# A change to a kernel

A Trainium2 kernel in raw Bass. Each change is traced through the code before it is run; then its result is given, and at the end why.

## The inputs

From the reference program:

~~~python
kernel_name = 'mk_gnn_ffn_d2_gnn_r8_9b8a14'
~~~

The reference program's inputs, by name, type and shape:

~~~text
x: float32 [1250, 512]
src: int32 [40000]
dst: int32 [40000]
L0_gnn_Ws_self: float32 [3, 512, 512]
L0_gnn_Ws_neigh: float32 [3, 512, 512]
L0_gnn_bs: float32 [3, 512]
L0_ffn_gate_w: float32 [16, 512]
L0_ffn_expert_bias: float32 [16]
L0_ffn_shared_gate_up: float32 [1024, 512]
L0_ffn_shared_down: float32 [512, 512]
L0_ffn_expert_gate_up: float32 [16, 1024, 512]
L0_ffn_expert_down: float32 [16, 512, 512]
L1_gnn_norm1_g: float32 [512]
L1_gnn_norm1_b: float32 [512]
L1_gnn_norm2_g: float32 [512]
L1_gnn_norm2_b: float32 [512]
L1_gnn_W_conv: float32 [512, 512]
L1_gnn_b_conv: float32 [512]
L1_gnn_Wq: float32 [512, 512]
L1_gnn_Wk: float32 [512, 512]
L1_gnn_Wv: float32 [512, 512]
L1_gnn_Wo: float32 [512, 512]
L1_gnn_proj: float32 [256, 64]
L1_ffn_input_patterns: float32 [256, 512]
L1_ffn_process_input_weights: float32 [1024, 256]
L1_ffn_process_values: float32 [1024, 256]
L1_ffn_output_input_weights: float32 [256, 256]
L1_ffn_output_patterns: float32 [256, 512]
~~~

## The kernel

This version passes the check below. Parts that the changes do not touch are left out, as marked.

~~~python
from contextlib import ExitStack
import concourse.bass as bass
import concourse.mybir as mybir
F32 = mybir.dt.float32
F32R = mybir.dt.float32r
BF16 = mybir.dt.bfloat16
FP16 = mybir.dt.float16
I32 = mybir.dt.int32
U32 = mybir.dt.uint32
ALU = mybir.AluOpType
ACT = mybir.ActivationFunctionType
AX = mybir.AxisListType
N_TOK, D = 1250, 512
TP = 125
NT = N_TOK // TP
KD = D // 128
# ... lines 17 to 43 left out
HEADS, DH, M_FEAT, N_DENSE = 8, 64, 256, 256
DENSE_TILES = -(-N_DENSE // TP)
# ... lines 46 to 55 left out
    def up(self):
        self.n += 1
        return 1
def build(nc, a):
    with ExitStack() as ctx:
        def sb(name, shape, dt=F32):
            return ctx.enter_context(nc.sbuf_tensor("sb_" + name, shape, dt))[:]
        def sem(name):
            return ctx.enter_context(nc.semaphore(name))
# ... lines 65 to 68 left out
        x_res = sb("x_res", [TP, NT, D])
        A_ROW = 1260
        a_reg = sb("a_reg", [128, NT * A_ROW])
        adj = a_reg[0:TP].rearrange("p (s n) -> p s n", s=NT)
        adj_hi = a_reg[0:TP].bitcast(BF16).rearrange("p (s n h) -> p s n h", s=NT, h=2)[:, :, :, 1]
        htok, htok_r = sb_twice("htok", [TP, NT, D])
# ... lines 75 to 79 left out
        w_reg, w_reg_r = sb_twice("w_reg", [128, 2, 6 * 1024])
        w_conv_flat = w_conv.rearrange("p k n -> p (k n)")
        blk = sb("blk", [128, 3584])
        ident = sb("ident", [128, 128])
        inv_deg = sb("inv_deg", [TP, NT])
        stats = sb("stats", [TP, NT, 6])
        whole_f = stats.rearrange("p t s -> p (t s)")[:, 0:N_EXP]
        mv = sb("mv", [TP, NT, 2])
        rstd = sb("rstd", [TP, NT])
        eps = sb("eps", [128, 1])
# ... lines 90 to 110 left out
        before = sb("before", [TP, TP], BF16)
# ... lines 112 to 119 left out
        psum = ctx.enter_context(nc.psum_tensor("psum", [128, 8, 512], F32))
# ... lines 121 to 197 left out
        tab_i = blk[0:1, 3230:3230 + TAB].bitcast(I32)
        shared_steps = [(o, w, f) for o, w in TOK_CHUNKS for f in range(KD)]
        xg = blk[:, 0:512]
        xgT = blk[:, 512:1024].rearrange("p (k n) -> p k n", k=KD)
        hid = blk[:, 1024:1536]
        hidT = blk[:, 1536:2048].rearrange("p (k n) -> p k n", k=KD)
        silg = blk[:, 2048:2560].rearrange("p (h n) -> p h n", h=2)
        y_blk = blk[:, 2560:3072]
        idx_all = blk[:, 3072:3072 + UNITS - PER_BLOCK + 1].bitcast(I32)
        idx = blk[:, 3228:3229].bitcast(I32)
        LAST_SLOT = 2
        a_slots = (1, 0)
        def expert_slot(slot):
            return w_reg[:, slot, :] if slot < LAST_SLOT else hT_conv[:, 0:6 * 1024]
        def expert_views(slot):
            w = expert_slot(slot)
            return (w[:, 0:W_UP].rearrange("p (k n) -> p k n", k=KD),
                    w[:, W_UP:].rearrange("p (k n) -> p k n", k=KD))
# ... lines 216 to 226 stand in the diff
        qf = w_reg[:, 0, 4096:5120].rearrange("p (r t m) -> p r t m", r=2, t=2)
        kf = w_reg[:, 0, 5120:6144].rearrange("p (r t m) -> p r t m", r=2, t=2)
        qfT = w_reg[:, 1, 1040:1552].rearrange("p (m n) -> p m n", m=2)
        conv_lo_rows = [w_reg_r[0:TP, 1, 1552 + i * D:1552 + (i + 1) * D] for i in range(NT - 2)] + [
            sil_r.rearrange("p h n -> p (h n)")[0:TP, 0:D], z_last]
        conv_ring = [hT_conv_r[0:TP, n * HALF_T * TP:(n + 1) * HALF_T * TP] for n in range(4)]
        v_ext = w_reg[:, 1, 0:1040].rearrange("p (t h d) -> p t h d", t=2, h=HEADS)
        attnT = w_reg[:, 0, 4096:6096].rearrange("p (k n) -> p k n", k=KD)
        sq = [w_reg[:, 1, 2576 + n * 1024:3600 + n * 1024].rearrange("p (f n) -> p f n", f=KD) for n in range(2)]
        h_attn = w_reg[0:TP, 0, 2048:4096].rearrange("p (t d) -> p t d", d=D)
        diag = s3[:, 0:32].rearrange("p (q t h) -> p q t h", q=2, t=2)
        k_max = s3[:, 32:40]
        k_max8, k_diag = s3[0:HEADS, 40:41], s3[0:HEADS, 41:49]
        ones8 = s3[0:HEADS, 49:177]
        k_bias = s3[:, 180:196].rearrange("p (t h) -> p t h", t=2)
        q_max = s3[:, 196:212].rearrange("p (t h) -> p t h", t=2)
        q_bias = s3[:, 212:228].rearrange("p (t h) -> p t h", t=2)
        rden = s3[:, 228:244].rearrange("p (t h) -> p t h", t=2)
# ... lines 245 to 251 stand in the diff
        w_pv = w_conv_flat.rearrange("p (k n) -> p k n", n=D_PV)
        w_oi_flat = z_reg[:, 2500:3012]
        w_oi_r = w_oi_flat.rearrange("p (k n) -> p k n", k=2)
        w_pi = w_reg[:, 0, 2048:4096].rearrange("p (k n) -> p k n", k=2)
        w_ip = w_reg[:, 0, 4096:5120].rearrange("p (k n) -> p k n", k=KD)
        w_op = w_reg[:, 0, 5120:6144].rearrange("p (k n) -> p k n", k=2)
        actsT = z_reg[:, 0:2 * N_TOK].rearrange("p (k n) -> p k n", k=2)
        acts = a_reg[0:TP, 0:NT * N_PROC].rearrange("p (t n) -> p t n", n=N_PROC)
        wexp = [a_reg[0:TP, 10240:11264], a_reg[0:TP, 11264:12288], htok_flat[:, 4096:5120]]
# ... lines 261 to 268 left out
        ch = blk[0:TP, 0:400]
# ... lines 270 to 275 left out
        bad_i = blk[0:1, 400:400 + NT].bitcast(I32)
        ones_col = blk[0:TP, 420:421]
        top_s = blk[0:TP, 424:432]
        ld_edges, ld_x, ld_w0, ld_w1, ld_router = (sem("ld_" + n) for n in ("edges", "x", "w0", "w1", "router"))
        ld_shared_up, ld_shared_down = (sem("ld_shared_" + n) for n in ("up", "down"))
        ld_up = [sem(f"ld_slot{n}_up") for n in range(3)]
        ld_down = [sem(f"ld_slot{n}_down") for n in range(3)]
        ld_wconv, ld_qkv, ld_wo, ld_proj, ld_norms, ld_last, ld_values = (
            sem("ld_" + n) for n in ("wconv", "qkv", "wo", "proj", "norms", "last", "values"))
        rows_stored = [sem(f"rows_stored{n}") for n in range(4)]
        list_zeroed, outs_filled, list_scattered = (sem(n) for n in ("list_zeroed", "outs_filled", "list_scattered"))
        ld_take = [sem(f"ld_take{r}") for r in range(NT)]
        out_stored = sem("out_stored")
        v_own, g_own = (sem(n) for n in ("vector_own", "pool_own"))
        edge_pool, edge_vec, dst_turned, runs_spread = (
            sem(n) for n in ("edge_pool", "edge_vec", "dst_turned", "runs_spread"))
        IDENT, IOTAS, WIN_IOTA, TURNS, A_ZERO = 2, 4, 5, 7, 8
        CONSTS, DST_F, NEG_LO, KEY0, REACH, KEY = 5, 6, 7, 8, 11, 13
        lo_squared, lo_ready, hot_ready, adj_mm, adj_added = (
            sem(n) for n in ("lo_squared", "lo_ready", "hot_ready", "adj_mm", "adj_added"))
        adj_whole, above_seen, flag_mm, flag_ready = (
            sem(n) for n in ("adj_whole", "above_seen", "flag_mm", "flag_ready"))
        deg_mm, deg_in, deg_turned, self_in, bias_added = (
            sem(n) for n in ("deg_mm", "deg_in", "deg_turned", "self_in", "bias_added"))
        ln_moments, ln_std, ln_out = (sem(n) for n in ("ln_moments", "ln_std", "ln_out"))
        turned, hT_in = sem("turned"), sem("hT_in")
        z_mm, z_hi, z_lo = (sem(n) for n in ("z_mm", "z_hi", "z_lo"))
        counts_in, half_mm = (sem(n) for n in ("counts_in", "half_mm"))
        self_mm, neigh_mm, self_added, node_sum, x_gnn = (
            sem(n) for n in ("self_mm", "neigh_mm", "self_added", "node_sum", "x_gnn"))
        route_pool, route_pe, route_act, route_vec = (sem("route_" + n) for n in ("pool", "pe", "act", "vec"))
# ... lines 307 to 310 left out
        gate_mm, up_mm, sil_ready, hid_s_ready, down_mm, x_shared = (
            sem(n) for n in ("gate_mm", "up_mm", "sil_ready", "hid_s_ready", "down_mm", "x_shared"))
        s_pass, s_idx, s_col, s_row, s_out = (
            sem(n) for n in ("gather_may_go", "idx_in", "idx_column", "rows_in", "block_out"))
        s_xt, s_xe, s_gu, s_sil, s_hid, s_ht, s_he, s_dn, s_y = (sem(n) for n in (
            "x_turned", "x_copied", "gate_up", "silu", "hidden", "hid_turned", "hid_copied", "down", "block_y"))
        slot_free, stored, experts_over, take_added = (
            sem(n) for n in ("slot_free", "blocks_stored", "experts_over", "take_added"))
        qkv_mm, qk_in, v_in, sq_ready = (sem(n) for n in ("qkv_mm", "qk_in", "v_in", "sq_ready"))
        prep_pe, prep_vec, bn_var, bn_std, xn_ready = (
            sem(n) for n in ("prep_pe", "prep_vec", "bn_var", "bn_std", "xn_ready"))
        XN_COEF = KD + 1
        DIAG_MM, KM_MM, KMAX_TURNED, K_BIAS_MM = 1, 9, 10, 11
        MEAN_W, HALF, V_ONES, DIAG, KM_READ, K_MAX8, K_DIAG, K_BIAS = 1, 4, 5, 6, 14, 15, 17, 19
        head_pe, head_vec, head_act = (sem("head_" + n) for n in ("pe", "vec", "act"))
# ... lines 326 to 336 stand in the diff
            sem(n) for n in ("thr_guess", "thr_refined", "thr_final", "counted_a", "counted_b", "counted_c"))
        neg_ready, bad_ready, bad_mm, bad_in, exp_ready = (
            sem(n) for n in ("neg_ready", "bad_ready", "bad_mm", "bad_in", "exp_ready"))
        weighed, w_inv_ready, w_turned, wT_in, agg_mm, agg_in = (
            sem(n) for n in ("weighed", "w_inv_ready", "w_turned", "wT_in", "agg_mm", "agg_in"))
# ... lines 342 to 347 stand in the diff
            return ins
        def tile(i):
            return slice(i * TP, (i + 1) * TP)
        def vec_moments(e, n, i):
            e.bn_stats(stats[:, i, :], x_res[:, i, :]).then_inc(v_own, v.up())
            e.wait_ge(v_own, v.n)
            e.bn_aggr(mv[:, i, :], stats[:, i, :]).then_inc(ln_moments, 1)
        def act_std(e, n, i):
            e.wait_ge(ln_moments, n * NT + i + 1)
            e.activation(rstd[:, i:i + 1], mv[:, i, 1:2], ACT.Sqrt, bias=eps[0:TP, :]).then_inc(ln_std, 1)
        def vec_rstd(e, n, i):
            e.wait_ge(ln_std, n * NT + i + 1)
            e.reciprocal(rstd[:, i:i + 1], rstd[:, i:i + 1]).then_inc(v_own, v.up())
            rstd_step[i] = v.n
        def vec_normed(e, n, i, out):
            e.wait_ge(v_own, rstd_step[i])
            e.tensor_scalar(out, x_res[:, i, :], mv[:, i, 0:1], rstd[:, i:i + 1],
                            ALU.subtract, ALU.mult).then_inc(ln_out, 1)
        def pe_turn(e, src, b):
            for k in range(KD):
                ins = e.transpose(psum[:, b, k * TP:(k + 1) * TP], src[:, k * 128:(k + 1) * 128], ident[0:TP, 0:TP])
            ins.then_inc(turned, 1)
        def act_turned(e, i, b, func=None):
            view = psum[:, b, 0:KD * TP].rearrange("p (k n) -> p k n", k=KD)
            if func is None:
                e.copy(hT[:, :, tile(i)], view).then_inc(hT_in, 1)
            else:
                e.activation(hT[:, :, tile(i)], view, func).then_inc(hT_in, 1)
# ... lines 376 to 386 left out
        def of_tiles(t, s, first=0, last=NT):
            return [first + t - s] if 0 <= t - s < last - first else []
        v, g_ = Count(), Count()
        rstd_step = {}
        Z_BEFORE, SUMS_IN_TURNS = 4, 6
# ... lines 392 to 429 left out
        def sync(e):
            e.dma_start(src_i, a["src"]).then_inc(ld_edges, 16)
            e.dma_start(dst_i, a["dst"]).then_inc(ld_edges, 16)
            e.dma_start(x_res[0:112], x_dram[0:112]).then_inc(ld_x, 16)
            e.dma_start(x_res[112:TP], x_dram[112:TP]).then_inc(ld_x, 16)
            e.dma_start(blk[0:TP, 0:N_GNN * D], a["L0_gnn_bs"].partition_broadcast(TP)).then_inc(ld_w0, 16)
            e.dma_start(w_flat[:, 0:2 * KD * D], a["w_gnn"][:, 0:2 * KD * D]).then_inc(ld_w0, 16)
            e.dma_start(w_flat[:, 2 * KD * D:], a["w_gnn"][:, 2 * KD * D:]).then_inc(ld_w1, 16)
            e.dma_start(gate_w.rearrange("p k n -> p (k n)"), a["L0_ffn_gate_w"]).then_inc(ld_router, 16)
            e.dma_start(bias16, a["L0_ffn_expert_bias"].partition_broadcast(TP)).then_inc(ld_router, 16)
            e.wait_ge(z_lo, 3 * NT)
            e.dma_start(w_reg[:, 0, 0:W_UP], a["w_shared"][:, 0:W_UP]).then_inc(ld_shared_up, 16)
            e.dma_start(w_reg[:, 0, W_UP:], a["w_shared"][:, W_UP:]).then_inc(ld_shared_down, 16)
            for i in range(NT):
                e.wait_ge(ln_out, NT + i + 1)
# ... lines 445 to 469 left out
            e.dma_start(w_reg[:, 1, :], a["w_qkv"]).then_inc(ld_qkv, 16)
# ... lines 471 to 473 left out
                e.dma_start(projT[h * 64:h * 64 + 64, :], a["projT"]).then_inc(ld_proj, 16)
            e.dma_start(n1[:, 0, :], a["L1_gnn_norm1_g"]).then_inc(ld_proj, 16)
            e.dma_start(n1[:, 1, :], a["L1_gnn_norm1_b"]).then_inc(ld_proj, 16)
# ... lines 477 to 485 stand in the diff
            e.wait_ge(neigh_mm, 4 * NT)
            e.dma_start(w_oi_flat, a["w_oi"]).then_inc(ld_values, 16)
            for i in range(NT):
                e.wait_ge(x_last, i + 1)
                e.dma_start(o_dram[i], x_res[:, i, :]).then_inc(out_stored, 16)
# ... lines 491 to 510 left out
        def gpsimd(e):
            e.memset(ident, 0.0).then_inc(edge_pool, 1)
# ... lines 513 to 524 left out
            e.memset(a_reg[:, A_ROW * NT // 2:], 0.0).then_inc(edge_pool, 1)
# ... lines 526 to 566 left out
            total = block_at(e, end)
            e.wait_ge(s_xt, total + 1)
            e.sem_inc(s_pass, 1)
            pool_gather(e, total, DUMMY, UNIT)
            e.wait_ge(stored, 1)
# ... lines 572 to 584 stand in the diff
                   allow_small_or_imprecise_dtypes=True).then_inc(chosen_pool, 1)
            for i in range(NT):
                e.wait_ge(thr_final, i + 1)
                if i >= 2:
# ... lines 589 to 593 left out
        def act_z_hi(e, l, i, b):
            e.wait_ge(z_mm, l * NT + i + 1)
            e.copy(z_hi_rows[i], psum[0:TP, b, :]).then_inc(z_hi, 1)
        def act_counts(e, l, i):
            for h in range(2):
                n = 2 * i + h
                before_it = n - (3 if l < N_GNN else 4)
                if before_it >= 0:
                    e.wait_ge(neigh_mm if before_it % 2 else half_mm, l * NT + before_it // 2 + 1)
                elif n == 0 and l > 0:
                    e.wait_ge(neigh_mm, l * NT)
                e.copy(counts_at(l, n), adj[:, h * HALF_T:(h + 1) * HALF_T, tile(i)]).then_inc(counts_in, 1)
        def act_self(e, i):
            e.wait_ge(self_mm, i + 1)
            e.copy(self_view(i), psum[0:TP, 5, 0:KD * TP].rearrange("p (k n) -> p k n", k=KD)).then_inc(self_in, 1)
            e.copy(self_tail[:, i, :], psum[0:TP, 5, KD * TP:D]).then_inc(self_in, 1)
# ... lines 610 to 615 left out
        def act_copy_rows(e, g):
            e.wait_ge(s_xt, g + 2)
            e.copy(xgT.rearrange("p k n -> p (k n)"), psum[:, 0, :]).then_inc(s_xe, 1)
        def act_block(e, g, unit):
# ... lines 620 to 625 left out
            e.copy(y_blk, psum[:, 5, :]).then_inc(s_y, 1)
            e.wait_ge(s_y, g + 2)
            e.dma_start(outs_dram[bass.ds(unit_of(e, unit) * UNIT, SLOTS), :], y_blk).then_inc(s_out, 16)
        def act_unit(e, g, unit):
# ... lines 630 to 634 left out
            e.copy(y_blk[:, 0:128], psum[:, 5, 0:128]).then_inc(s_y, 1)
# ... lines 636 to 644 left out
        def act_exp(e, i):
# ... lines 646 to 648 left out
            e.activation(wexp[i % 3], acts[:, i, :], ACT.Exp, bias=neg_max[:, i:i + 1]).then_inc(exp_ready, 1)
        def act_bad(e, i):
            e.wait_ge(bad_mm, i + 1)
            e.copy(bad_i[:, i:i + 1], psum[0:1, 0, 0:1]).then_inc(bad_in, 1)
        def act_count_below(e, i):
# ... lines 654 to 656 left out
            e.activation(junk[:, 0, :], below[:, i % 2, :], ACT.Identity, accum_out=cnt[:, i:i + 1]).then_inc(counted_c, 1)
        def act_projected(e, n):
            if n < 4:
                e.wait_ge(qkv_mm, n + 1)
                e.mul(qk[n // 2][:, 2 * (n % 2):2 * (n % 2) + 2, :].rearrange("p f n -> p (f n)"),
                      psum[:, n, :], scale).then_inc(qk_in, 1)
# ... lines 663 to 666 left out
        def act_head_features(e, h):
            r, bk, bq = h % 2, 2 * (h % 2), 2 * (h % 2) + 1
            e.wait_ge(head_pe, PER_HEAD_PE * h + K_MM)
            e.wait_ge(prep_vec, K_BIAS)
            if h >= 2:
                e.wait_ge(head_pe, PER_HEAD_PE * (h - 2) + KV_MM)
            for s in range(2):
                e.activation(kf[:, r, s, :], psum[:, bk, s * 256:(s + 1) * 256], ACT.Exp,
                             bias=k_bias[:, s, h:h + 1]).then_inc(head_act, 1)
# ... lines 676 to 678 left out
            for s in range(2):
                e.activation(qf[:, r, s, :], psum[:, bq, s * 256:(s + 1) * 256], ACT.Exp,
                             bias=q_bias[:, s, h:h + 1]).then_inc(head_act, 1)
# ... lines 682 to 686 left out
        def scalar(e):
            e.wait_ge(edge_vec, NEG_LO)
            e.wait_ge(edge_pool, IOTAS)
            for t in range(STEPS):
                if t < STATIC_RUNS:
                    if t >= 2:
                        e.wait_ge(lo_ready, t - 1)
                    for j in range(3):
                        c = RUN * t + j
                        e.activation(sq_lo[t % 2][:, j, :], neg_iota, ACT.Square, bias=neg_lo[:, c:c + 1],
                                     scale=-1.0).then_inc(lo_squared, 1)
                if 1 <= t <= STATIC_RUNS:
# ... lines 699 to 702 left out
                    e.activation(hot_lo[r % 2][:, 0:3, :], sq_lo[r % 2], ACT.Relu, bias=1.0,
                                 scale=-1.0).then_inc(lo_ready, 1)
# ... lines 705 to 722 left out
            for n, (o, w) in enumerate(TOK_CHUNKS):
                e.wait_ge(deg_mm, 1)
                e.copy(deg_row[:, o:o + w], psum[0:1, n, 0:w]).then_inc(deg_in, 1)
# ... lines 726 to 746 left out
            e.dma_start(outs_dram[FILL_FROM:, :].rearrange("(b p) d -> p b d", p=SLOTS),
                        zero_rows.unsqueeze(1).to_broadcast([128, (N_SLOTS - FILL_FROM) // SLOTS, D])).then_inc(outs_filled, 16)
            e.wait_ge(x_gnn, NT)
            for c, (o, w) in enumerate(TOK_CHUNKS):
                e.wait_ge(route_pe, c + 1)
                e.copy(logits_t[:, o:o + w], psum[0:N_EXP, c % 2, 0:w]).then_inc(route_act, 1)
# ... lines 753 to 773 left out
            total = block_at(e, end)
            e.wait_ge(s_out, total * 16 + 16)
            e.sem_inc(stored, 1)
            for t in range(NT + 2):
                for i in of_tiles(t, 0):
                    act_std(e, 2, i)
                if t == NT:
                    e.wait_ge(qk_in, 4)
                    for n in range(2):
                        e.square(sq[n], qk[n]).then_inc(sq_ready, 1)
# ... lines 784 to 786 left out
                for n in of_tiles(t, DENSE_TILES + 1, 0, 6):
                    act_projected(e, n)
            e.wait_ge(bn_var, KD)
            e.activation(bsc, bmv[:, :, 1], ACT.Sqrt, bias=eps).then_inc(bn_std, 1)
            e.wait_ge(bn_var, XN_COEF)
            for k in range(2, KD):
                e.activation(hT[:, k, :], hT[:, k, :], ACT.Identity, bias=bsh[:, k:k + 1],
                             scale=bsc[:, k:k + 1]).then_inc(xn_ready, 1)
# ... lines 795 to 808 left out
            for i in range(SUMS_IN_TURNS + 1, NT - 1):
                act_counts(e, 3, i)
            e.wait_ge(head_pe, PER_HEAD_PE * HEADS)
            for i in range(4):
# ... lines 813 to 830 stand in the diff
                e.activation(actsT[:, n % 2, o:o + w], psum[:, n, 0:w], ACT.Gelu).then_inc(ia_in, 1)
            e.wait_ge(x_two, NT + 1)
            for t in range(NT + 2):
# ... lines 834 to 856 left out
            for t in range(EARLY, NT + 5):
# ... lines 858 to 864 left out
                for i in of_tiles(t, 4):
# ... lines 866 to 868 left out
                    e.copy(aggT[:, i % 2], psum[:, 4, 0:2 * TP].rearrange("p (k n) -> p k n", k=2)).then_inc(aggT_in, 1)
# ... lines 870 to 877 left out
                for i in of_tiles(t, 3):
# ... lines 879 to 882 left out
                    e.activation(agg[:, i % 2, :], psum[0:TP, 3, 0:D_PV], ACT.Copy,
                                 scale=w_inv[:, i:i + 1]).then_inc(agg_in, 1)
# ... lines 885 to 890 left out
        def vec_z(e, l, i, b, lo_rows):
            e.wait_ge(z_hi, l * NT + i + 1)
            e.tensor_tensor(lo_rows[i], psum[0:TP, b, :], z_hi_rows[i].bitcast(F32), ALU.subtract).then_inc(z_lo, 1)
        def vec_first_node_sum(e, i):
            row, cols = node_row[:, i % 2, :], KD * TP
            e.wait_ge(self_in, 2 * i + 2)
            e.wait_ge(neigh_mm, i + 1)
            e.wait_ge(turned, NT + i - 1 if i >= 2 else NT)
            e.scalar_tensor_tensor(row[:, 0:cols].rearrange("p (k n) -> p k n", k=KD),
                                   psum[0:TP, 5 + i % 2, 0:cols].rearrange("p (k n) -> p k n", k=KD),
                                   inv_deg[:, i:i + 1], self_view(i), ALU.mult, ALU.add).then_inc(bias_added, 1)
# ... lines 902 to 905 left out
        def vec_node_sum(e, l, i):
# ... lines 907 to 910 left out
            e.wait_ge(neigh_mm, n + 1)
# ... lines 912 to 950 left out
        def vec_table(e):
# ... lines 952 to 981 left out
            e.tensor_tensor(tab_f[:, T_BLOCK:T_BLOCK + N_TURNS], blocks_to, blocks_in, ALU.subtract).then_inc(v_own, v.up())
# ... lines 983 to 1011 left out
        def vec_token_stats(e, c):
            first, last = STAT_TILES[c]
            e.wait_ge(hT_in, 4 * NT + last)
            for k in range(KD):
                e.bn_stats(bst[:, k, c, :], hT[:, k, first * TP:last * TP]).then_inc(v_own, v.up())
        def vec_head_features(e, h):
# ... lines 1018 to 1024 left out
            e.scalar_tensor_tensor(q_bias[:, :, h], diag[:, 0, :, h], -1.0, q_max[:, :, h], ALU.mult,
                                   ALU.subtract).then_inc(head_vec, 1)
            e.wait_ge(head_act, PER_HEAD_ACT * h + QF_EXP)
            e.tensor_scalar(qf[:, r], qf[:, r], inv_root_m, K_EPS, ALU.mult, ALU.add).then_inc(head_vec, 1)
        def vec_head_products(e, h):
# ... lines 1030 to 1038 left out
            e.reciprocal(rden[:, :, h], rden[:, :, h]).then_inc(v_own, v.up())
            e.wait_ge(v_own, v.n)
            for s in range(2):
                e.tensor_scalar(attn[:, s, h * DH:(h + 1) * DH], out[:, s, 0:DH], rden[:, s, h:h + 1], None,
                                ALU.mult).then_inc(head_vec, 1)
# ... lines 1044 to 1050 stand in the diff
        def vec_guess(e, i):
            c = slice(i, i + 1)
            e.wait_ge(acts_in, 2 * i + 2)
            e.tensor_scalar(thr[:, c], act_sum[:, i, 0:1], act_sum[:, i, 1:2], GUESS, ALU.add,
# ... lines 1055 to 1091 left out
        def vec_weigh(e, i):
# ... lines 1093 to 1110 left out
            e.reciprocal(w_inv[:, i:i + 1], w_sum[:, i:i + 1]).then_inc(w_inv_ready, 1)
        def vec_keys(e):
            e.tensor_scalar(base, first_dst, float(N_TOK - WIN), None, ALU.min).then_inc(v_own, v.up())
            e.tensor_tensor(by_run(gap), by_run(dst_f), first_dst.unsqueeze(2).to_broadcast([TP, RUNS, RUN]),
                            ALU.subtract).then_inc(v_own, v.up())
            e.wait_ge(v_own, v.n)
            e.tensor_tensor(by_run(key), by_run(key0), base.unsqueeze(2).to_broadcast([TP, RUNS, RUN]),
                            ALU.subtract).then_inc(v_own, v.up())
# ... lines 1119 to 1121 left out
        def vector(e):
# ... lines 1123 to 1126 left out
            e.memset(eps, NORM_EPS).then_inc(edge_vec, 1)
            e.memset(minus_exact, -EXACT).then_inc(v_own, v.up())
            e.memset(a_reg[:, 0:A_ROW * NT // 2], 0.0).then_inc(v_own, v.up())
# ... lines 1130 to 1135 left out
            e.scalar_tensor_tensor(neg_lo, tile_i, float(TP), src_i, ALU.mult, ALU.subtract).then_inc(edge_vec, 1)
# ... lines 1137 to 1149 left out
            e.tensor_tensor(run_span, psum[0:TP, 1, RUNS:2 * RUNS], first_dst, ALU.subtract).then_inc(v_own, v.up())
# ... lines 1151 to 1302 left out
            e.reciprocal(denom, denom).then_inc(v_own, v.up())
# ... lines 1304 to 1332 left out
            e.tensor_tensor(base_f, base_f, n_unit_f, ALU.subtract).then_inc(v_own, v.up())
# ... lines 1334 to 1360 left out
            for i in range(NT):
                e.wait_ge(down_mm, i + 1)
                e.tensor_tensor(x_res[:, i, :], x_res[:, i, :], psum[0:TP, 2 + i % 6, :], ALU.add).then_inc(x_shared, 1)
# ... lines 1364 to 1376 left out
            for i in range(NT):
                vec_taken(e, i)
                e.wait_ge(take_added, TOP_K * (i + 1))
                vec_moments(e, 2, i)
# ... lines 1381 to 1387 stand in the diff
                        e.memset(half[odd * DH:(odd + 1) * DH, odd:odd + 1], 0.5).then_inc(prep_vec, 1)
                if i == 7:
                    vec_token_stats(e, 0)
            vec_rstd(e, 2, NT - 1)
            vec_normed(e, 2, NT - 1, htok[:, NT - 1, :])
            e.wait_ge(qkv_mm, 6)
            e.memset(v_ext[:, :, :, DH:DH + 1], 1.0).then_inc(prep_vec, 1)
# ... lines 1395 to 1400 left out
            e.tensor_copy(diag.rearrange("p q t h -> p (q t h)"), psum[:, 0, 0:4 * HEADS]).then_inc(prep_vec, 1)
            e.wait_ge(bn_std, 1)
            e.reciprocal(bsc, bsc).then_inc(v_own, v.up())
# ... lines 1404 to 1409 left out
            e.tensor_tensor(bsh, n1[:, 1, :], bsh, ALU.subtract).then_inc(bn_var, 1)
# ... lines 1411 to 1414 left out
            for h in range(HEADS):
                e.wait_ge(prep_pe, DIAG_MM + h + 1)
                e.reduce_max(k_max[:, h:h + 1], psum[:, 1 + h % 3, :], AX.X).then_inc(prep_vec, 1)
# ... lines 1418 to 1420 left out
            e.reduce_max(k_max8, psum[0:HEADS, 4, 0:128], AX.X).then_inc(prep_vec, 1)
            e.wait_ge(prep_vec, K_MAX8)
            e.tensor_scalar(k_diag, ident[0:HEADS, 0:HEADS], k_max8, None, ALU.mult).then_inc(prep_vec, 1)
            e.memset(ones8, 1.0).then_inc(prep_vec, 1)
            vec_z(e, 3, 2, 6, conv_lo_rows)
            e.wait_ge(prep_pe, K_BIAS_MM)
            for s in range(2):
                e.scalar_tensor_tensor(k_bias[:, s, :], diag[:, 1, s, :], -1.0, psum[:, 5, 0:HEADS], ALU.mult,
                                       ALU.subtract).then_inc(prep_vec, 1)
            vec_z(e, 3, 3, 7, conv_lo_rows)
            e.wait_ge(ld_norms, 3 * 16)
            for t in range(HEADS + 1):
# ... lines 1433 to 1436 left out
                for what, i in conv_work[t]:
                    if what == "z":
                        vec_z(e, 3, i, 6 + i % 2, conv_lo_rows)
                    else:
                        vec_convolved(e, i)
            for s in range(2):
                e.wait_ge(at_turned, s + 1)
                e.tensor_copy(attnT[:, :, s * 128:(s + 1) * 128],
                              psum[:, s, :].rearrange("p (k n) -> p k n", k=KD)).then_inc(attnT_in, 1)
            e.wait_ge(attnT_in, 2)
# ... lines 1447 to 1484 stand in the diff
                    e.wait_ge(counted_b, i + 1)
                    vec_refine(e, i, thr_final)
                for i in of_tiles(t, 2):
# ... lines 1488 to 1498 left out
            for t in range(EARLY, NT + 5):
                for i in of_tiles(t, 5):
                    e.wait_ge(pat_mm, i + 1)
                    e.tensor_tensor(x_res[:, i, :], x_res[:, i, :], psum[0:TP, 6 + i % 2, :], ALU.add).then_inc(x_last, 1)
# ... lines 1503 to 1508 left out
        def pe_z(e, l, i, w, b):
            group(e, psum[0:TP, b, :], [(hT[:, k, tile(i)], w[:, k, :]) for k in range(KD)]).then_inc(z_mm, 1)
        def pe_first_product(e, n):
# ... lines 1512 to 1516 left out
            if n % 8 == 0:
                e.wait_ge(hT_in, i + 1)
# ... lines 1519 to 1527 left out
        def pe_neighbours(e, flag, l, i, b, lo_rows):
            pairs = [(s, z) for s in range(NT) for z in (z_hi_rows, lo_rows)]
            with e.If(flag > 0):
# ... lines 1531 to 1536 left out
                ins.then_inc(neigh_mm, 1)
            with e.Else():
# ... lines 1539 to 1545 left out
                ins.then_inc(neigh_mm, 1)
# ... lines 1547 to 1594 left out
        def pe_unit(e, slot, landing, g):
# ... lines 1596 to 1609 left out
            e.transpose(psum[:, 3, 0:128], hid[:, 0:128], ident).then_inc(s_ht, 2)
# ... lines 1611 to 1621 left out
        def pe_slot_free(e):
            e.matmul(psum[0:1, 6, 0:2], ident[:, 0:1], ident[:, 0:2], start=True, stop=True).then_inc(slot_free, 1)
        def pe_turn_normed(e, i):
            e.wait_ge(ln_out, 2 * NT + i + 1)
            if i >= 2:
                e.wait_ge(hT_in, 4 * NT + i - 1)
            pe_turn(e, htok[:, i, :], 6 + i % 2)
# ... lines 1629 to 1631 left out
                e.wait_ge(z_lo, 3 * NT + i - 1)
            pe_z(e, 3, i, w_conv, 6 + i % 2)
        def pe_conv_sum(e, flag, i):
            e.wait_ge(z_lo, 4 * NT)
# ... lines 1636 to 1641 stand in the diff
                ins = e.matmul(psum[:, b, s * 256:(s + 1) * 256], qk[n][rows, h // 2, s * 128:(s + 1) * 128],
                               projT[rows, :], start=True, stop=True)
            return ins
        def pe_head_features(e, h):
# ... lines 1646 to 1649 left out
        def pe_head_products(e, h):
# ... lines 1651 to 1660 left out
            for m in range(2):
                for s in range(2):
                    ins = e.transpose(psum[:, 5, m * 256 + s * 128:m * 256 + (s + 1) * 128],
                                      qf[:, r, s, m * 128:(m + 1) * 128], ident)
# ... lines 1665 to 1672 left out
        def tensor(e):
# ... lines 1674 to 1680 left out
            for t in range(STATIC_RUNS):
                for i in every(t, FIRST_LN + 4, 2):
                    e.wait_ge(ln_out, i + 1)
                    if i >= 2:
                        e.wait_ge(hT_in, i - 1)
# ... lines 1686 to 1719 left out
            flag = e.value_load(lo_flag[0:1, 0:1], min_val=0, max_val=1)
# ... lines 1721 to 1726 left out
            for l in range(N_GNN):
                if l > 0:
                    for i in range(NT):
                        n = l * NT + i
                        e.wait_ge(hT_in, n + 1)
# ... lines 1732 to 1734 left out
                for t in range(NT + after):
                    for i in of_tiles(t, after):
                        n = (l + 1) * NT + i
                        if l == N_GNN - 1:
                            e.wait_ge(ln_out, NT + i + 1)
# ... lines 1740 to 1784 left out
            group(e, psum[:, 0, 256:256 + N_EXP], [(ones_b, picked[:, j, :]) for j in range(NT)]).then_inc(route_pe, 1)
# ... lines 1786 to 1817 left out
            e.matmul(psum[0:1, 6, 0:2], ident[:, 0:1], ident[:, 0:2], start=True, stop=True).then_inc(experts_over, 1)
            for i in range(DENSE_TILES):
                pe_turn_normed(e, i)
            e.wait_ge(hT_in, 4 * NT + DENSE_TILES)
# ... lines 1822 to 1838 left out
            e.wait_ge(prep_vec, HALF)
# ... lines 1840 to 1849 left out
            for h in range(HEADS):
                if h >= 3:
                    e.wait_ge(prep_vec, DIAG + h - 2)
# ... lines 1853 to 1855 left out
            e.wait_ge(prep_vec, KM_READ)
            e.transpose(psum[0:HEADS, 4, 0:128], k_max, ident).then_inc(prep_pe, 1)
            pe_conv_z(e, 2)
            e.wait_ge(prep_vec, K_DIAG)
            e.matmul(psum[:, 5, 0:HEADS], ones8, k_diag, start=True, stop=True).then_inc(prep_pe, 1)
            pe_conv_z(e, 3)
            e.wait_ge(prep_vec, K_BIAS)
            e.wait_ge(hT_in, 5 * NT)
            for t in range(HEADS + 1):
# ... lines 1865 to 1868 left out
                for what, i in conv_work[t]:
                    if what == "z":
                        pe_conv_z(e, i)
                    else:
                        pe_conv_sum(e, flag, i)
            e.wait_ge(head_vec, PER_HEAD_VEC * HEADS)
            for s in range(2):
                for k in range(KD):
                    ins = e.transpose(psum[:, s, k * 128:(k + 1) * 128], attn[:, s, k * 128:(k + 1) * 128], ident)
                ins.then_inc(at_turned, 1)
            pe_conv_sum(e, flag, SUMS_IN_TURNS)
            e.wait_ge(attnT_in, 3)
# ... lines 1881 to 1904 stand in the diff
                (o, w), f = TOK_CHUNKS[n // 2], n % 2
                group(e, psum[:, n, 0:w], [(w_ip[:, k, f * 128:(f + 1) * 128], hT[:, k, o:o + w])
                                           for k in range(KD)]).then_inc(ia_mm, 1)
            e.wait_ge(ia_in, 6)
            for i in range(NT):
                for h in range(2):
# ... lines 1911 to 1913 left out
                    group(e, psum[0:TP, n % 4, :], [(actsT[:, k, tile(i)], w_pi[:, k, h * 512:(h + 1) * 512])
# ... lines 1915 to 1917 left out
            for t in range(EARLY, NT + 5):
                for i in of_tiles(t, 3):
                    e.wait_ge(w_inv_ready, i + 1)
                    for g in range(2):
                        if i >= 1:
                            e.wait_ge(wT_in, 2 * (i - 1) + g + 1)
                        for k in range(4):
                            c = (4 * g + k) * 128
                            ins = e.transpose(psum[:, 1 + g, k * TP:(k + 1) * TP], wexp[i % 3][:, c:c + 128],
                                              ident[0:TP, 0:TP])
# ... lines 1928 to 1967 left out
def host_arrays(inputs):
# ... lines 1969 to 1981 left out
    out["w_qkv"] = np.concatenate([by_blocks(g[n]) for n in ("L1_gnn_Wq", "L1_gnn_Wk", "L1_gnn_Wv")], axis=1)
    out["w_last"] = np.concatenate([by_blocks(w) for w in (
        g["L1_gnn_Wo"], g["L1_ffn_process_input_weights"].T, g["L1_ffn_input_patterns"].T,
        g["L1_ffn_output_patterns"])], axis=1)
# ... lines 1986 to 1995 stand in the diff
    import numpy as np
    import concourse.bacc as bacc
    from concourse.bass_utils import run_bass_kernel_spmd
# ... lines 1999 to 2002 left out
    aps["out"] = nc.dram_tensor("out", [N_TOK, D], F32, kind="ExternalOutput").ap()
# ... lines 2004 to 2006 left out
~~~

## The check

Each version is built for the chip and then run in the instruction-level simulator with its race detector on. The run must end, and the outputs must be finite and agree with the reference within bounds. A version can fail by a data race, a semaphore race, a deadlock, NaN or inf, wrong values, a read of memory that it has not written, or a refusal by the build. The simulator fills memory that was never written with NaN and refuses most reads of bytes that still belong to an earlier tile.

## Change 1, to the kernel above

~~~diff
--- before.py
+++ after.py
@@ -216,11 +216,12 @@
         ring = z_reg[0:TP, :].rearrange("p (r n) -> p r n", n=D)
         w_q, w_k, w_v = (w_reg[:, 1, n * 2048:(n + 1) * 2048].rearrange("p (k n) -> p k n", k=KD) for n in range(3))
         w_o = w_reg[:, 0, 0:2048].rearrange("p (k n) -> p k n", k=KD)
-        rows3 = blk[0:TP, 0:1536].rearrange("p (m d) -> p m d", d=D)
+        b_conv = blk[0:TP, 0:D]
+        diag_s, diag_c = (blk[:, (1 + n) * D:(2 + n) * D] for n in range(2))
         attn = blk[:, 1536:2560].rearrange("p (t d) -> p t d", d=D)
         projT = blk[:, 2560:2816]
         kv = blk[:, 2816:3076].rearrange("p (r m d) -> p r m d", r=2, m=2)
-        mean_w = blk[0:TP, 3076:3201]
+        ones_w = blk[:, 3076:3201]
         half = blk[:, 3202:3204]
         s3 = blk[:, 3204:3584]
         qk = [w_reg[:, 0, 2048 + n * 1024:3072 + n * 1024].rearrange("p (f n) -> p f n", f=KD) for n in range(2)]
@@ -245,7 +246,12 @@
         bst = s3[:, 250:322].rearrange("p (k c s) -> p k c s", k=KD, c=3)
         bmv = s3[:, 322:330].rearrange("p (k s) -> p k s", k=KD)
         bsc, bsh = s3[:, 330:334], s3[:, 334:338]
-        squares = a_reg[0:TP, 0:NT * D].rearrange("p (t n) -> p t n", n=D)
+        squares = [w_reg[0:TP, 1, n * D:(n + 1) * D] for n in range(3)] + [
+            blk[0:TP, 1536 + n * D:1536 + (n + 1) * D] for n in range(3)]
+        n2 = s3[:, 340:348].rearrange("p (m k) -> p m k", m=2)
+        sums_a, sums2 = s3[:, 348:356], s3[:, 356:364]
+        factor2, shift2, std2 = s3[:, 364:368], s3[:, 32:36], s3[:, 36:40]
+        norm_shift = s3[0:TP, 0:NT]
         sc2 = w_reg[0:TP, 1, 1552:1552 + D]
         scale = DH ** -0.25
         inv_root_m = M_FEAT ** -0.5
@@ -326,11 +332,11 @@
         K_MM, Q_MM, KV_MM, QF_TURNED, ATT_MM, PER_HEAD_PE = 1, 2, 3, 4, 5, 5
         KF, Q_BIAS, QF, KV_IN, ATT, PER_HEAD_VEC = 1, 2, 3, 4, 6, 6
         KF_EXP, QF_EXP, QFT_IN, PER_HEAD_ACT = 2, 4, 5, 5
-        at_turned, attnT_in, ha_mm, ha_in, shifted = (
-            sem(n) for n in ("at_turned", "attnT_in", "ha_mm", "ha_in", "shifted"))
-        conv_added, y_ready, mean_mm, centered, squared, var_mm, var_std, scaled_vec, scaled_pool, x_two = (
-            sem(n) for n in ("conv_added", "y_ready", "mean_mm", "centered", "squared", "var_mm",
-                             "var_std", "scaled_vec", "scaled_pool", "x_two"))
+        at_turned, attnT_in, ha_mm, ha_in, sq_summed = (
+            sem(n) for n in ("at_turned", "attnT_in", "ha_mm", "ha_in", "sq_summed"))
+        conv_added, y_ready, centered, x_mm, ln_coef, scaled_pool, x_two = (
+            sem(n) for n in ("conv_added", "y_ready", "centered", "x_mm", "ln_coef", "scaled_pool", "x_two"))
+        bn2_pe, bn2_act, bn2_vec = (sem(n) for n in ("bn2_pe", "bn2_act", "bn2_vec"))
         ia_mm, ia_in, chosen_pool, proc_mm, acts_in = (
             sem(n) for n in ("ia_mm", "ia_in", "chosen_pool", "proc_mm", "acts_in"))
         thr_guess, thr_refined, thr_final, counted_a, counted_b, counted_c = (
@@ -342,6 +348,10 @@
         agg_turned, aggT_in, o_mm, outT_in, pat_mm, x_last = (
             sem(n) for n in ("agg_turned", "aggT_in", "o_mm", "outT_in", "pat_mm", "x_last"))
         BELOW = 2
+        LEAD_MEAN, SUMS_A, SUMS_B, FACTOR_ROW = 1, 2, 3, 4
+        SQUARED, STD, DIAG_C, ROW_IN = NT, NT + 1, NT + 1 + KD, NT + 2 + KD
+        VAR, DIAG_S, SHIFT = 1, 1 + KD, 2 + KD
+        LEAD = 6
         def group(e, out, pairs):
             for n, (l, r) in enumerate(pairs):
                 ins = e.matmul(out, l, r, start=(n == 0), stop=(n == len(pairs) - 1))
@@ -477,9 +487,10 @@
             e.wait_ge(take_added, TOP_K * NT)
             e.dma_start(w_conv_flat, a["L1_gnn_W_conv"]).then_inc(ld_wconv, 16)
             e.dma_start(w_reg[:, 0, 0:KD * D], a["w_last"][:, 0:KD * D]).then_inc(ld_wo, 16)
-            for n, name in enumerate(("L1_gnn_b_conv", "L1_gnn_norm2_g", "L1_gnn_norm2_b")):
-                e.dma_start(rows3[:, n, :], a[name].partition_broadcast(TP)).then_inc(ld_norms, 16)
-            e.wait_ge(y_ready, NT)
+            e.dma_start(b_conv, a["L1_gnn_b_conv"].partition_broadcast(TP)).then_inc(ld_norms, 16)
+            e.dma_start(n2[:, 0, :], a["L1_gnn_norm2_g"]).then_inc(ld_norms, 16)
+            e.dma_start(n2[:, 1, :], a["L1_gnn_norm2_b"]).then_inc(ld_norms, 16)
+            e.wait_ge(centered, NT)
             e.dma_start(w_reg[:, 0, KD * D:], a["w_last"][:, KD * D:]).then_inc(ld_last, 16)
             e.wait_ge(z_mm, 4 * NT)
             e.dma_start(w_conv_flat, a["w_values"]).then_inc(ld_values, 16)
@@ -572,13 +583,14 @@
             e.wait_ge(down_mm, NT)
             for i in range(NT):
                 pool_take(e, i)
-            e.wait_ge(ld_norms, 3 * 16)
-            for i in range(NT):
-                e.wait_ge(ln_out, 2 * NT + i + 1)
-                e.tensor_tensor(x_res[:, i, :], x_res[:, i, :], rows3[:, 2, :], ALU.add).then_inc(shifted, 1)
-            e.wait_ge(scaled_vec, 1)
-            e.wait_ge(squared, NT)
+            for i in range(1, LEAD):
+                e.wait_ge(bn2_act, i + 1)
+                if i >= 2:
+                    e.wait_ge(sq_summed, i - 1)
+                e.tensor_tensor(squares[0], squares[0], squares[i], ALU.add).then_inc(sq_summed, 1)
+            e.wait_ge(bn2_act, ROW_IN)
             for i in range(1, NT, 2):
+                e.wait_ge(centered, i + 1)
                 e.tensor_tensor(htok[:, i, :], htok[:, i, :], sc2, ALU.mult).then_inc(scaled_pool, 1)
             e.wait_ge(x_two, NT)
             e.iota(iota16, [[1, 16]], base=0, channel_multiplier=0,
@@ -813,18 +825,29 @@
                 e.wait_ge(ha_mm, i + 1)
                 e.copy(h_attn[:, i, :], psum[0:TP, 2 + i, :]).then_inc(ha_in, 1)
             act_counts(e, 3, NT - 1)
-            e.wait_ge(neigh_mm, 4 * NT)
             for i in range(NT):
                 e.wait_ge(centered, i + 1)
-                e.square(squares[:, i, :], htok[:, i, :]).then_inc(squared, 1)
-            e.wait_ge(var_mm, 1)
-            e.activation(sc2, psum[0:TP, 1, :], ACT.Sqrt, bias=eps[0:TP, :]).then_inc(var_std, 1)
-            for t in range(NT + 4):
+                if i >= LEAD:
+                    e.wait_ge(sq_summed, i - LEAD + 1)
+                e.square(squares[i if i < LEAD else i - LEAD + 1], htok[:, i, :]).then_inc(bn2_act, 1)
+            e.wait_ge(bn2_vec, VAR)
+            e.activation(std2, sums2[:, KD:], ACT.Sqrt, bias=eps).then_inc(bn2_act, 1)
+            e.wait_ge(bn2_vec, SHIFT)
+            for k in range(KD):
+                e.activation(diag_c[:, k * 128:(k + 1) * 128], ident, ACT.Copy,
+                             scale=shift2[:, k:k + 1]).then_inc(bn2_act, 1)
+            e.wait_ge(bn2_pe, FACTOR_ROW)
+            e.copy(sc2, psum[0:TP, 2, :]).then_inc(bn2_act, 1)
+            for t in range(NT + 5):
+                for i in of_tiles(t, 2):
+                    act_std(e, 3, i)
+                for i in of_tiles(t, 3):
+                    e.wait_ge(ln_coef, i + 1)
+                    e.activation(htok[:, i, :], x_res[:, i, :], ACT.Identity, bias=norm_shift[:, i:i + 1],
+                                 scale=rstd[:, i:i + 1]).then_inc(ln_out, 1)
                 for i in of_tiles(t, 4):
                     e.wait_ge(turned, 5 * NT + i + 1)
                     act_turned(e, i, i % 6)
-                for i in of_tiles(t, 2):
-                    act_std(e, 3, i)
             for n in range(6):
                 o, w = TOK_CHUNKS[n // 2]
                 e.wait_ge(ia_mm, n + 1)
@@ -1044,7 +1067,7 @@
         def vec_convolved(e, i):
             e.wait_ge(neigh_mm, 3 * NT + i + 1)
             total = psum[0:TP, 6 + i % 2, :]
-            e.scalar_tensor_tensor(total, total, inv_deg[:, i:i + 1], rows3[:, 0, :], ALU.mult,
+            e.scalar_tensor_tensor(total, total, inv_deg[:, i:i + 1], b_conv, ALU.mult,
                                    ALU.add).then_inc(v_own, v.up())
             e.wait_ge(v_own, v.n)
             e.scalar_tensor_tensor(htok[:, i, :], total, 0.0, htok[:, i, :], ALU.max, ALU.add).then_inc(conv_added, 1)
@@ -1381,7 +1404,7 @@
                 if i == DENSE_TILES:
                     e.wait_ge(stored, 1)
                     e.wait_ge(experts_over, 1)
-                    e.memset(mean_w, 1.0 / N_TOK).then_inc(prep_vec, 1)
+                    e.memset(ones_w, 1.0).then_inc(prep_vec, 1)
                     e.memset(half, 0.0).then_inc(prep_vec, 1)
                     e.wait_ge(prep_vec, MEAN_W + 1)
                     for odd in range(2):
@@ -1447,38 +1470,66 @@
             e.tensor_copy(attnT[:, :, N_DENSE:4 * TP],
                           attnT[:, :, N_DENSE - 1:N_DENSE].to_broadcast([128, KD, 4 * TP - N_DENSE])).then_inc(attnT_in, 1)
             vec_convolved(e, SUMS_IN_TURNS)
-            for i in range(NT):
-                if i > SUMS_IN_TURNS:
-                    vec_convolved(e, i)
+            for i in range(LEAD):
                 e.wait_ge(conv_added, i + 1)
-                e.wait_ge(ha_in, min(i, 3) + 1)
+                e.wait_ge(ha_in, min(i, DENSE_TILES) + 1)
                 e.tensor_tensor(htok[:, i, :], htok[:, i, :], h_attn[:, min(i, DENSE_TILES), :],
                                 ALU.add).then_inc(y_ready, 1)
-            e.wait_ge(mean_mm, 1)
+            vec_convolved(e, SUMS_IN_TURNS + 1)
+            e.wait_ge(bn2_pe, LEAD_MEAN)
+            off, rest_h = psum[0:TP, 0, :], h_attn[:, DENSE_TILES, :]
+            e.wait_ge(y_ready, LEAD)
+            e.scalar_tensor_tensor(rest_h, off, -1.0 / (LEAD * TP), rest_h, ALU.mult, ALU.add).then_inc(v_own, v.up())
             for i in range(NT):
-                e.tensor_tensor(htok[:, i, :], htok[:, i, :], psum[0:TP, 0, :], ALU.subtract).then_inc(centered, 1)
-            e.wait_ge(var_std, 1)
-            e.reciprocal(sc2, sc2).then_inc(v_own, v.up())
-            e.wait_ge(v_own, v.n)
-            e.tensor_tensor(sc2, sc2, rows3[:, 1, :], ALU.mult).then_inc(scaled_vec, 1)
-            e.wait_ge(scaled_vec, 1)
-            e.wait_ge(squared, NT)
+                if i > SUMS_IN_TURNS + 1:
+                    vec_convolved(e, i)
+                if i < LEAD:
+                    e.scalar_tensor_tensor(htok[:, i, :], off, -1.0 / (LEAD * TP), htok[:, i, :], ALU.mult,
+                                           ALU.add).then_inc(centered, 1)
+                else:
+                    e.wait_ge(conv_added, i + 1)
+                    e.wait_ge(v_own, v.n)
+                    e.tensor_tensor(htok[:, i, :], htok[:, i, :], rest_h, ALU.add).then_inc(centered, 1)
+            e.wait_ge(bn2_pe, SUMS_A)
+            e.tensor_scalar(sums_a, psum[:, 1, 0:2 * KD], 1.0 / N_TOK, None, ALU.mult).then_inc(v_own, v.up())
+            e.wait_ge(v_own, v.n)
+            e.wait_ge(bn2_pe, SUMS_B)
+            e.scalar_tensor_tensor(sums2, psum[:, 1, 2 * KD:4 * KD], 1.0 / N_TOK, sums_a, ALU.mult,
+                                   ALU.add).then_inc(v_own, v.up())
+            e.wait_ge(v_own, v.n)
+            e.tensor_tensor(sums_a[:, 0:KD], sums2[:, 0:KD], sums2[:, 0:KD], ALU.mult).then_inc(v_own, v.up())
+            e.wait_ge(v_own, v.n)
+            e.tensor_tensor(sums2[:, KD:], sums2[:, KD:], sums_a[:, 0:KD], ALU.subtract).then_inc(bn2_vec, 1)
+            e.wait_ge(bn2_act, STD)
+            e.reciprocal(std2, std2).then_inc(v_own, v.up())
+            e.wait_ge(v_own, v.n)
+            e.wait_ge(ld_norms, 3 * 16)
+            e.tensor_tensor(factor2, std2, n2[:, 0, :], ALU.mult).then_inc(v_own, v.up())
+            e.wait_ge(v_own, v.n)
+            for k in range(KD):
+                e.tensor_scalar(diag_s[:, k * 128:(k + 1) * 128], ident, factor2[:, k:k + 1], None,
+                                ALU.mult).then_inc(bn2_vec, 1)
+            e.tensor_tensor(shift2, sums2[:, 0:KD], factor2, ALU.mult).then_inc(v_own, v.up())
+            e.wait_ge(v_own, v.n)
+            e.tensor_tensor(shift2, n2[:, 1, :], shift2, ALU.subtract).then_inc(bn2_vec, 1)
+            e.wait_ge(bn2_act, ROW_IN)
             for t in range(NT + 3):
-                for i in of_tiles(t, 3):
-                    vec_normed(e, 3, i, htok[:, i, :])
                 for i in of_tiles(t, 2):
                     vec_rstd(e, 3, i)
+                    e.wait_ge(v_own, rstd_step[i])
+                    e.scalar_tensor_tensor(norm_shift[:, i:i + 1], mv[:, i, 0:1], -1.0, rstd[:, i:i + 1], ALU.mult,
+                                           ALU.mult).then_inc(ln_coef, 1)
                 for i in of_tiles(t, 1):
                     e.wait_ge(x_two, i + 1)
                     vec_moments(e, 3, i)
                 for i in of_tiles(t, 0):
                     if i % 2 == 0:
-                        e.tensor_tensor(htok[:, i, :], htok[:, i, :], sc2, ALU.mult).then_inc(scaled_vec, 1)
-                        e.wait_ge(scaled_vec, 1 + i // 2 + 1)
+                        e.tensor_tensor(htok[:, i, :], htok[:, i, :], sc2, ALU.mult).then_inc(v_own, v.up())
+                        e.wait_ge(v_own, v.n)
                     else:
                         e.wait_ge(scaled_pool, i // 2 + 1)
-                    e.wait_ge(shifted, i + 1)
-                    e.tensor_tensor(x_res[:, i, :], x_res[:, i, :], htok[:, i, :], ALU.add).then_inc(x_two, 1)
+                    e.wait_ge(x_mm, i + 1)
+                    e.tensor_tensor(x_res[:, i, :], htok[:, i, :], psum[0:TP, 6 + i % 2, :], ALU.add).then_inc(x_two, 1)
             e.memset(ones_col, 1.0).then_inc(x_two, 1)
             for t in range(NT + 3):
                 for i in of_tiles(t, 3):
@@ -1636,6 +1687,8 @@
             if i >= 2:
                 e.wait_ge(conv_added, i - 1)
             pe_neighbours(e, flag, 3, i, 6 + i % 2, conv_lo_rows)
+        def pe_residual(e, i):
+            e.matmul(psum[0:TP, 6 + i % 2, :], ident[0:TP, 0:TP], x_res[:, i, :], start=True, stop=False)
         def pe_features(e, n, h, b):
             rows = slice(64 * (h % 2), 64 * (h % 2) + 64)
             for s in range(2):
@@ -1881,24 +1934,51 @@
             e.wait_ge(ld_wo, 16)
             for i in range(4):
                 group(e, psum[0:TP, 2 + i, :], [(attnT[:, k, tile(i)], w_o[:, k, :]) for k in range(KD)]).then_inc(ha_mm, 1)
-            for i in range(SUMS_IN_TURNS + 1, NT - 1):
+            pe_conv_sum(e, flag, SUMS_IN_TURNS + 1)
+            for i in range(LEAD):
+                e.wait_ge(y_ready, i + 1)
+                ins = e.matmul(psum[0:TP, 0, :], ones_w[0:TP, :], htok[:, i, :], start=(i == 0), stop=(i == LEAD - 1))
+            ins.then_inc(bn2_pe, 1)
+            for i in range(SUMS_IN_TURNS + 2, NT):
                 pe_conv_sum(e, flag, i)
-            for i in range(NT):
-                if i == SUMS_IN_TURNS + 1:
-                    pe_conv_sum(e, flag, NT - 1)
-                e.wait_ge(y_ready, i + 1)
-                ins = e.matmul(psum[0:TP, 0, :], mean_w, htok[:, i, :], start=(i == 0), stop=(i == NT - 1))
-            ins.then_inc(mean_mm, 1)
-            for i in range(NT):
-                e.wait_ge(squared, i + 1)
-                ins = e.matmul(psum[0:TP, 1, :], mean_w, squares[:, i, :], start=(i == 0), stop=(i == NT - 1))
-            ins.then_inc(var_mm, 1)
+            e.wait_ge(centered, NT - 1)
+            for k in range(KD):
+                group(e, psum[:, 1, k:k + 1], [(htok[:, i, k * 128:(k + 1) * 128], ones_w[0:TP, 0:1])
+                                               for i in range(LEAD, NT - 1)])
+            e.wait_ge(sq_summed, LEAD - 1)
+            e.wait_ge(bn2_act, SQUARED - 1)
+            for k in range(KD):
+                ins = group(e, psum[:, 1, KD + k:KD + k + 1], [(squares[n][:, k * 128:(k + 1) * 128], ones_w[0:TP, 0:1])
+                                                               for n in range(NT - LEAD)])
+            ins.then_inc(bn2_pe, 1)
+            e.wait_ge(conv_added, NT - 1)
+            pe_residual(e, 0)
+            e.wait_ge(centered, NT)
+            for k in range(KD):
+                group(e, psum[:, 1, 2 * KD + k:2 * KD + k + 1], [(htok[:, NT - 1, k * 128:(k + 1) * 128],
+                                                                  ones_w[0:TP, 0:1])])
+            e.wait_ge(bn2_act, SQUARED)
+            for k in range(KD):
+                ins = group(e, psum[:, 1, 3 * KD + k:3 * KD + k + 1], [(squares[NT - LEAD][:, k * 128:(k + 1) * 128],
+                                                                        ones_w[0:TP, 0:1])])
+            ins.then_inc(bn2_pe, 1)
+            e.wait_ge(conv_added, NT)
+            pe_residual(e, 1)
             e.wait_ge(ha_in, 4)
-            for i in range(NT):
-                e.wait_ge(ln_out, 3 * NT + i + 1)
-                if i >= 6:
-                    e.wait_ge(hT_in, 5 * NT + i - 5)
-                pe_turn(e, htok[:, i, :], i % 6)
+            e.wait_ge(bn2_vec, DIAG_S)
+            e.matmul(psum[0:TP, 2, :], ones_w, diag_s, start=True, stop=True).then_inc(bn2_pe, 1)
+            e.wait_ge(bn2_act, DIAG_C)
+            for t in range(NT + 3):
+                for i in of_tiles(t, 0):
+                    if i >= 2:
+                        e.wait_ge(x_two, i - 1)
+                        pe_residual(e, i)
+                    e.matmul(psum[0:TP, 6 + i % 2, :], ones_w, diag_c, start=False, stop=True).then_inc(x_mm, 1)
+                for i in of_tiles(t, 3):
+                    e.wait_ge(ln_out, 3 * NT + i + 1)
+                    if i >= 6:
+                        e.wait_ge(hT_in, 5 * NT + i - 5)
+                    pe_turn(e, htok[:, i, :], i % 6)
             e.wait_ge(hT_in, 6 * NT)
             e.wait_ge(ld_last, 16)
             for n in range(6):
@@ -1986,10 +2066,9 @@
     out["w_values"] = by_blocks(g["L1_ffn_process_values"])
     out["w_oi"] = by_blocks(g["L1_ffn_output_input_weights"].T)
     out["projT"] = np.ascontiguousarray(g["L1_gnn_proj"].T)
-    for n in ("L1_gnn_norm1_g", "L1_gnn_norm1_b"):
+    for n in ("L1_gnn_norm1_g", "L1_gnn_norm1_b", "L1_gnn_norm2_g", "L1_gnn_norm2_b"):
         out[n] = np.ascontiguousarray(g[n].reshape(KD, 128).T)
-    for n in ("L1_gnn_b_conv", "L1_gnn_norm2_g", "L1_gnn_norm2_b"):
-        out[n] = g[n]
+    out["L1_gnn_b_conv"] = g["L1_gnn_b_conv"]
     out["L1_gnn_W_conv"] = by_blocks(g["L1_gnn_W_conv"])
     return out
 def kernel(**inputs):
~~~

### Trace

1. Hunks in order.
- Views: `rows3` becomes `b_conv` (blk 0:512) with `diag_s` (512:1024) and `diag_c` (1024:1536). `mean_w` becomes `ones_w`, 128 rows.
- `squares` becomes six rows: three in w_reg slot 1 columns 0:1536, three in blk 1536:3072. Small views are added in `s3`.
- Semaphores: `sq_summed`, `x_mm`, `ln_coef`, `bn2_pe`, `bn2_act`, `bn2_vec` are new. `shifted`, `mean_mm`, `squared`, `var_mm`, `var_std`, `scaled_vec` go.
- Sync: norm2 parameters go to `n2`, and `ld_last` waits on `centered`.
- Pool: five additions of squares, then odd tiles scaled.
- ScalarE: squares, std, `diag_c`, the `sc2` copy, and the normalised output.
- Vector: lead mean, centering, sums, coefficients, LayerNorm coefficients.
- PE: lead sum in bank 0, column sums in bank 1, factor row in bank 2, residual in banks 6 and 7.
- Host: norm2 parameters reshaped to [128, KD].

2. Do the `s3` views fit and stay apart? `s3` is 380 wide. `n2` 340:348, `sums_a` 348:356, `sums2` 356:364 and `factor2` 364:368 follow `bsh`, which ends at 338. `shift2` 32:36 and `std2` 36:40 replace `k_max`, and `norm_shift` 0:10 replaces `diag`; both old views belong to attention heads that PE finished before the lead mean. `n2[:, m, :]` is [128, 4], as is the host array. All three norm loads are awaited by `e.wait_ge(ld_norms, 3 * 16)`, the full total.

3. Are the square rows free? Rows 0 to 2 end at column 1536, over `v_ext` (0:1040) and `qfT` (1040:1552). They stop short of `conv_lo_rows[0]` at 1552. Rows 3 to 5 cover `attn`, `projT` and most of `kv`, ending at 3072, before `ones_w` at 3076. The first square waits for `centered >= 1`, which follows `bn2_pe >= LEAD_MEAN`; PE issued that after all head products and attention transposes. The Trainium skill on TensorE states that matmuls complete in program order, so those readers are done.

4. Square recycling. i=6 writes row 1 after `sq_summed >= 1`; i=7 row 2 after 2; i=8 row 3 after 3; i=9 row 4 after 4. Each count means that Pool has consumed that row. Pool's chain waits `sq_summed >= i-1` from i=2, so its read-modify-writes of row 0 are ordered. PE reads rows 0 to 3 after `sq_summed >= 5` and `bn2_act >= 9`: the six-tile sum and tiles 6, 7, 8. Row 4 is read after `bn2_act >= 10`. All ten tiles are counted once.

5. Semaphore constants. `bn2_act`: ten squares, std at 11, four diagonals to 15, row at 16; `STD`=11, `DIAG_C`=15, `ROW_IN`=16. `bn2_vec`: variance 1, four diagonals to 5, shift 6; `DIAG_S`=5, `SHIFT`=6. `bn2_pe`: 1, 2, 3, 4. Each counter has one producing engine.

6. Can the convolution order deadlock? Vector convolves tile 6, makes six `y_ready`, then convolves tile 7. PE runs sum 7 before the lead matmuls. PE sums 8 and 9 need `conv_added` 7 and 8, and both precede Vector's wait for `LEAD_MEAN`. ScalarE's counts for tile 9 need at most the product of tile 7. Vector reaches centering for tiles 8 and 9 once `neigh_mm` 39 and 40 arrive. No cycle.

7. Values. `DENSE_TILES` is ceil(256/125)=3, so `rest_h` is row 3. Lead tiles 3 to 5 read it for `y_ready`; its in-place update follows `e.wait_ge(y_ready, LEAD)`. Bank 0 holds the sum over 750 tokens, and the scale is -1/750. Lead tiles then sum to nearly zero, so summing tiles 6 to 9 over 1250 gives the mean. E[x²]-mean² gives the variance. `ones_w.T @ diag` spreads each feature's coefficient to every token, and the shift is b minus mean times factor. The algebra closes.

8. `w_last` overwrites slot 0 from 2048 after `centered >= 10`. `h_attn` has its last read in that centering, and `attnT` was read by the matmuls behind `ha_in`. Closed. `sc2` overwrites `conv_lo_rows[0]` after `FACTOR_ROW`, which PE issues after every neighbour product.

9. Residual banks. Residual 0 writes bank 6 after `conv_added >= 9`, so tile 8's reader is done; residual 1 writes bank 7 after 10. For i>=2, `e.wait_ge(x_two, i - 1)` covers tile i-2's read of the same bank. The start=False matmul adds where the residual set the bits, with no other start in that bank between. Bank 2 is protected by `ha_in >= 4`.

10. Bank 1: does anything separate the read of part A from the writes of part B? PE ends part A with the increment to `SUMS_A`, in columns 0:8. Vector then runs `e.tensor_scalar(sums_a, psum[:, 1, 0:2 * KD], ...)` after `e.wait_ge(bn2_pe, SUMS_A)`. PE goes on: `conv_added >= 9`, residual 0 in bank 6, `centered >= NT`, then `group(e, psum[:, 1, 2 * KD + k:...])`, columns 8:12 of the same bank, then 12:16 after `bn2_act >= SQUARED`.

11. Could one of those waits carry the Vector read? `centered` reaches 10 in the loop before Vector's wait for `SUMS_A`, so it precedes the read. `conv_added` is older still. `bn2_act >= 10` follows `centered` and `sq_summed`, neither of which depends on `sums_a`. No PE wait before the part B matmuls follows the read. Vector's later `SUMS_B` wait orders only its second read.

12. Do disjoint columns excuse it? The Trainium skill's PSUM page says that a TensorE write and a VectorE read in one bank and quadrant at once raise a collision even at disjoint columns, and asks for guarding by bank. Both accesses span all 128 partitions, so every quadrant is shared. Residual 0 may delay PE in practice, but time is not an edge. The clearing of written-bits by each column's start does not hurt: every group is complete when the next starts.

13. Tail. PE at t issues `x_mm` t, then the turn of tile t-3. Vector at t=2 gives `ln_coef` 1, and ScalarE at t=3 gives that tile's output. At t=9 PE needs `x_two >= 8`, which needs only earlier tiles. `norm_shift` reads `rstd` after `rstd_step[i]`. ScalarE overwrites `htok[:, i, :]` after `ln_coef`, itself after `x_two` read it. Turns into banks 0 and 1 come long after their readers. Closed.

14. Weighing. Values, counts and buffer reuse close. One fault remains: bank 1 is read by Vector for part A while PE may write part B, with nothing ordering the two. The byte ranges are disjoint, so the forecast depends on detection by bank, which the check's mention of PSUM bank conflicts supports. The expected failure is a data race.

Verdict before the run: it fails with a data race (chance of passing: 30 in 100).

### Result

The version failed with a data race.

~~~text
PsumBankConflict: PSUM bank conflict (core 0): DVE READ(psum) and the earlier PE WRITE(psum) both use PSUM bank 1, partitions 0-31, and nothing orders them: the earlier instruction is PE instruction #3499 and engine DVE is only synchronized with PE instructions through #3490.
Prior Instruction I-12460 :  PE Matmult out=[dt.float32@psum_set+527:[[4096, 128], [1, 1]]] in=[dt.float32@sb_blk_set+3076:[[3584, 125], [1, 1]], dt.float32@sb_blk_set+2432:[[3584, 125], [1, 128]]] start_tensor_calc=True stop_tensor_calc=True tile_size=(128, 128) tile_position=(0, 0)  update:S[bn2_pe]++1
Current Instruction I-6199 : DVE TensorScalarPtr wait:S[bn2_pe]>=2 out=[dt.float32@sb_blk_set+3552:[[3584, 128], [1, 8]]] in=[dt.float32@psum_set+512:[[4096, 128], [1, 8]], 0.0008] op0=AluOpType.mult reverse0=False op1=AluOpType.bypass reverse1=False apply_transpose=False is_tensor_scalar_addr=False is_scalar_tensor_tensor=False is_tensor_tensor_scan=False negate_second_output=False  update:S[vector_own]++1
~~~

## Trying a fix

Steps 10 to 12 found this: PE #3499 is part B's last column, offset 527 in bank 1; the DVE read is part A's, ordered only through #3490. Part B needs another bank; bank 0 is free after the existing `centered >= NT` wait, with no new edge.

~~~diff
--- before.py
+++ after.py
@@ -1495,5 +1495,5 @@
             e.wait_ge(v_own, v.n)
             e.wait_ge(bn2_pe, SUMS_B)
-            e.scalar_tensor_tensor(sums2, psum[:, 1, 2 * KD:4 * KD], 1.0 / N_TOK, sums_a, ALU.mult,
+            e.scalar_tensor_tensor(sums2, psum[:, 0, 2 * KD:4 * KD], 1.0 / N_TOK, sums_a, ALU.mult,
                                    ALU.add).then_inc(v_own, v.up())
             e.wait_ge(v_own, v.n)
@@ -1956,9 +1956,9 @@
             e.wait_ge(centered, NT)
             for k in range(KD):
-                group(e, psum[:, 1, 2 * KD + k:2 * KD + k + 1], [(htok[:, NT - 1, k * 128:(k + 1) * 128],
+                group(e, psum[:, 0, 2 * KD + k:2 * KD + k + 1], [(htok[:, NT - 1, k * 128:(k + 1) * 128],
                                                                   ones_w[0:TP, 0:1])])
             e.wait_ge(bn2_act, SQUARED)
             for k in range(KD):
-                ins = group(e, psum[:, 1, 3 * KD + k:3 * KD + k + 1], [(squares[NT - LEAD][:, k * 128:(k + 1) * 128],
+                ins = group(e, psum[:, 0, 3 * KD + k:3 * KD + k + 1], [(squares[NT - LEAD][:, k * 128:(k + 1) * 128],
                                                                         ones_w[0:TP, 0:1])])
             ins.then_inc(bn2_pe, 1)
~~~

Part A alone stays in bank 1. The last reads of `off` in bank 0 precede `centered >= NT`, and the turn of tile 0 into that bank follows `ln_out`, long after the `SUMS_B` read. No count or buffer size changes. The remaining risk is a second fault hidden behind the first, in left-out code or in the rebuilt tail. Chance of passing: 82 in 100.

The patched version passed the check.

The run confirms that the cause was right and that bank 0 serves part B in the simulator; the patched version was not run on a chip. The patch cures the fault and gives up neither an overlap nor a part of the change. A PE wait for Vector's part A read would also do, at the price of that overlap. The three moved lines were tested only together.

## Why change 1 failed

The rule that decides is on the Trainium skill's PSUM page: accesses by two engines are kept apart by bank and quadrant, not by address. Before the change the squares were summed in one stage, and ScalarE read bank 1 after `var_mm`. A run on a chip can go wrong too: accesses that overlap in time raise `PSUM_COLLISION` and colliding reads mostly return wrong data. Whether these two overlap in time on a chip was not tested.

The trace in hindsight. The forecast was right, for the right cause; steps 10 to 12 decided it. One supporting remark is false: step 14 says that the check mentions PSUM bank conflicts, but the printed check lists a data race in general terms. The support for detection by bank before the run was the rule in step 12. The result settles step 14's doubt: detection goes by bank.

To carry over. When two engines access the same 32-partition quadrant of one PSUM bank, check that a wait or a chain of waits orders the two accesses, even when the columns are disjoint. A result handed over in two stages through the same quadrant of one bank needs this between the read of the first stage and the write of the second. When a stage moves to another bank, check that bank's last reader and its next writer as well.
